# A change to a kernel

A Trainium2 kernel in raw Bass. Each change is traced through the code before it is run; then its result is given, and at the end why.

## The inputs

From the reference program:

~~~python
kernel_name = 'mk_seq_postln_d1_jaxref_r8_99b0c4'
~~~

The reference program's inputs, by name, type and shape:

~~~text
L0_attn_input_embeds: bfloat16 [8, 256, 128]
L0_attn_Wq: bfloat16 [1024, 128]
L0_attn_bq: bfloat16 [1024]
L0_attn_Wk: bfloat16 [1024, 128]
L0_attn_bk: bfloat16 [1024]
L0_attn_Wv: bfloat16 [1024, 128]
L0_attn_bv: bfloat16 [1024]
L0_attn_Wo: bfloat16 [128, 1024]
L0_attn_bo: bfloat16 [128]
L0_ffn_gate_w: float32 [128, 8]
L0_ffn_w1: float32 [8, 128, 64]
L0_ffn_b1: float32 [8, 64]
L0_ffn_w2: float32 [8, 64, 128]
L0_ffn_b2: float32 [8, 128]
~~~

## The kernel

This version passes the check below. Parts that the changes do not touch are left out, as marked.

~~~python
from contextlib import ExitStack
import concourse.bass as bass
import numpy as np
from concourse import mybir
ALU = mybir.AluOpType
ACT = mybir.ActivationFunctionType
BF16 = mybir.dt.bfloat16
F32 = mybir.dt.float32
U32 = mybir.dt.uint32
AX_X = mybir.AxisListType.X
P = 128
S = 256
HID = 128
NH = 16
DH = 64
NB = 8
TOK = NB * S
UH = 8
UNITS = NB * NH // UH
QT = S // P
EXPERTS = 8
EH = 64
NE = EXPERTS * EH // P
TC = 512
TT = TC // P
TILES = TOK // P
ROPE_BASE = 10000.0
EPS = 1e-5
EARLY = 3
M_ROW = 64
ROPE_DMAS = 8
TWO_ONES = 0x3F803F80
W_ROWS = 96
def columns(parts):
    at, first = {}, 0
    for name, width in parts:
        at[name] = (first, first + width)
        first += width
    return at, first
PACK_B, COLS_B = columns([("wv", NH * DH), ("wqk1", 2 * 4 * P), ("wqk01", 4 * P), ("cos", S), ("sin", S),
                          ("wqk00", 4 * P), ("bqk", 16), ("xT0", S), ("xT1", TOK - S), ("wo", 8 * HID),
                          ("bo", HID), ("ident", P)])
PACK_F, COLS_F = columns([("w1", EXPERTS * EH), ("gate_w", EXPERTS), ("b1", NE), ("w2", NE * HID), ("b2", HID),
                          ("expert_id", EXPERTS)])
def postln_block(nc, packed_b, packed_f, expert_of, repeated_bv, out):
    with ExitStack() as ctx:
        def sb(name, shape, dt):
            return ctx.enter_context(nc.sbuf_tensor(name, shape, dt))
        def sem(name):
            return ctx.enter_context(nc.semaphore(name))
        in_b = sb("in_b", [P, COLS_B], BF16)
        in_f = sb("in_f", [P, COLS_F], F32)
        def part_b(name):
            return in_b[:, PACK_B[name][0]:PACK_B[name][1]]
        def part_f(name):
            return in_f[:, PACK_F[name][0]:PACK_F[name][1]]
        wqk = [[part_b("wqk00"), part_b("wqk01")],
               [part_b("wqk1")[:, 0:4 * P], part_b("wqk1")[:, 4 * P:8 * P]]]
        wqk = [[w.rearrange("p (a c m) -> p a c m", a=2, m=P) for w in of_unit] for of_unit in wqk]
        wv_sb = part_b("wv")
        wo_sb = part_b("wo").rearrange("p (c d) -> p c d", d=HID)
        bo_sb = part_b("bo")[0:1, :]
        cos_sb = part_b("cos")
        sin_sb = part_b("sin")
        id_sb = part_b("ident")
        xT_sb = in_b[:, PACK_B["xT0"][0]:PACK_B["xT1"][1]]
        bqk = sb("bqk", [P, 2, 8], F32)
        bv_rep = sb("bv_rep", [P, 8, P], BF16)
        ones_row = sb("ones_row", [1, P], BF16)
        bias = sb("bias", [P, HID], F32)
        bias_r = sb("bias_r", [P, HID], F32)
        bias_p = sb("bias_p", [P, HID], BF16)
        row_share = sb("row_share", [P, P], BF16)
        raw = sb("raw", [P, 2, 2, 2, 2, S], BF16)
        by_cos = sb("by_cos", [P, 2, 2, 2, S], BF16)
        by_sin = sb("by_sin", [P, 2, 2, 2, S], BF16)
        roped = sb("roped", [P, 2, 2, 2, 2, S], BF16)
        qk = sb("qk", [P, 4, 2, 4, 2, S], BF16)
        v_sb = sb("v_sb", [P, 2, 2, NH, DH + 1], BF16)
        row_max = sb("row_max", [P, 2, 4, 2, QT], BF16)
        mT_sb = sb("mT_sb", [UH * QT, 2, P], BF16)
        probs = sb("probs", [P, 4, QT, S], BF16)
# ... lines 83 to 133 left out
        def bank(name):
            return ctx.enter_context(nc.psum_tensor(name, [P, 512], F32))
        ps_s = [bank(f"ps_s{i}") for i in range(2)]
        ps_t = [bank(f"ps_t{i}") for i in range(2)]
        ps_o = [bank(f"ps_o{i}") for i in range(2)]
        ps_m = [bank(f"ps_m{i}") for i in range(2)]
        first_banks = [ps_s[0], ps_s[1], ps_t[0], ps_t[1]]
        second_banks = [ps_s[0], ps_s[1], ps_o[0], ps_o[1]]
        in_first = sem("in_first")
        in_table = sem("in_table")
        in_second = sem("in_second")
        in_rest = sem("in_rest")
        in_late = sem("in_late")
        half_ready = sem("half_ready")
        consts_ready = sem("consts_ready")
        bv_ready = sem("bv_ready")
        bias_ready = sem("bias_ready")
        bias_read = sem("bias_read")
        bias_step = sem("bias_step")
        pad_ready = sem("pad_ready")
        pool_pad = sem("pool_pad")
        split_step = sem("split_step")
        proj_ready = sem("proj_ready")
        raw_ready = sem("raw_ready")
        sin_ready = sem("sin_ready")
        cos_ready = sem("cos_ready")
        products_ready = sem("products_ready")
        first_sin = sem("first_sin")
        rope_ready = sem("rope_ready")
        qk_in = [sem(f"qk_in{i}") for i in range(4)]
        m_in = [sem(f"m_in{i}") for i in range(2)]
        v_proj = sem("v_proj")
# ... lines 166 to 196 left out
        LN_STEPS = 4
        MT_COL = 4 * (DH + 1)
        G_STEPS = 16
        X1_TURNS = [(0, 8), (8, 4), (12, 4)]
        X1_BANK = (1, 0, 1)
        ROUTED = [(0, TILES - TT), (TILES - TT, TT)]
        PIECES = [(TT * tc, TT) for tc in range(TOK // TC - 1)] + [(TILES - TT, TT // 2), (TILES - TT // 2, TT // 2)]
        PIECE_BANKS = [ps_o[0], ps_o[1], ps_o[0], ps_o[1], ps_m[1]]
        LAST = NB - 1
        Z_STEPS = 4
        ON_POOL = 2
        def maxima_at(T, i):
            u, h = (T + 1, EARLY + i) if i < UH - EARLY else (T + 2, i - (UH - EARLY))
            return [(u, h)] if 0 <= u < UNITS else []
        def copies_in(u):
            return 16 * (ROPE_DMAS * (u // 4 + 1) + u // 4)
        block = ctx.enter_context(nc.Block())
        def need(eng, s, value):
            if isinstance(value, int) and value <= 0:
                return
            eng.wait_ge(s, value)
        def run(eng, slot):
            for T in range(1, UNITS + 1):
                slot(T, 0)
        def n(it, per_unit, units, more=0):
            return it * (4 * per_unit) + (per_unit * units + more)
        def has(T):
            return dict(attend=0 <= T < UNITS, maxima=0 <= T + 1 < UNITS, value=0 <= T + 2 < UNITS,
                        rotate=0 <= T + 3 < UNITS, project=0 <= T + 4 < UNITS, close=T in range(2, UNITS, 2),
                        out=T in range(3, UNITS, 2))
        @block.sync
        def _(sp):
            first, end = PACK_B["wqk00"][0], PACK_B["xT0"][1]
            second = PACK_B["wqk01"][0]
            sp.dma_start(in_b[:, first:end], packed_b[:, first:end]).then_inc(in_first, 16)
            sp.dma_start(in_b[:, 0:second], packed_b[:, 0:second]).then_inc(in_second, 16)
            sp.dma_start(in_b[:, end:COLS_B], packed_b[:, end:COLS_B]).then_inc(in_rest, 16)
            def maxima_row(u):
                sp.wait_ge(mT_ready, u + 1)
                if u == 0:
                    sp.wait_ge(pad_ready, 4)
                    sp.wait_ge(pool_pad, 4)
                sp.dma_start(qk[M_ROW:M_ROW + 1, u % 4, 0], mT_sb[:, u % 2, :]).then_inc(m_in[u % 2], 16)
            def clear_row(u):
                sp.wait_ge(t_ready, UH * (u - 3))
                sp.dma_start(qk[M_ROW:M_ROW + 1, u % 4, 0], qk[M_ROW + 1:M_ROW + 2, u % 4, 0]).then_inc(qk_in[u % 4], 16)
            def regroup(u, first=0, end=8):
                sp.wait_ge(rope_ready, 2 * u + 2)
                for g in range(4):
                    for half in range(2):
                        if not first <= 2 * g + half < end:
                            continue
                        sp.dma_start(qk[32 * half:32 * half + 32, u % 4, :, g],
                                     roped[32 * g:32 * g + 32, u % 2, half]).then_inc(qk_in[u % 4], 16)
            def slot(T, it):
                s = has(T)
                if s["rotate"] and T >= 1:
                    clear_row(T + 3)
                ahead = 3 if s["rotate"] and T >= 1 else 0
                if ahead:
                    regroup(T + 3, 0, ahead)
                if s["maxima"]:
                    maxima_row(T + 1)
                if s["rotate"]:
                    regroup(T + 3, ahead)
                if T == 3:
                    sp.dma_start(in_f[:], packed_f).then_inc(in_late, 16)
                    sp.dma_start(exp_of[:], expert_of).then_inc(in_late, 16)
            regroup(0)
            maxima_row(0)
            sp.dma_start(bv_rep[:], repeated_bv).then_inc(bv_ready, 16)
            regroup(1)
            sp.wait_ge(rope_ready, 6)
            for g in range(2):
                for half in range(2):
                    sp.dma_start(qk[32 * half:32 * half + 32, 2, :, g],
                                 roped[32 * g:32 * g + 32, 0, half]).then_inc(qk_in[2], 16)
            slot(0, 0)
            run(sp, slot)
            for p, (first, count) in enumerate(PIECES):
                sp.wait_ge(y_out, p + 1)
                sp.dma_start(out[:, first:first + count, :], y_sb[:, p % 2, 0:count]).then_inc(stored[p % 2], 16)
            for i in range(2):
                sp.wait_ge(stored[i], 16 * len(PIECES[i::2]))
        @block.tensor
        def _(pe):
            read_out = [None, None]
            def take(i, reader, value):
                if read_out[i] is not None:
                    pe.wait_ge(*read_out[i])
                read_out[i] = (reader, value)
            pe.wait_ge(in_first, 16)
            def project(u, g, a, bank):
                take(bank, raw_ready, 4 * u + 2 * g + a + 1)
                if u == 0 and g == 1:
                    pe.wait_ge(in_table, 16)
                tok = (u // 2) * S
                for half in range(2):
                    mm = nc.tensor.matmul(ps_m[bank][:, half * S:half * S + S], wqk[u % 2][g][:, a, half, :],
                                          xT_sb[:, tok:tok + S], start=True, stop=True)
                mm.then_inc(proj_ready, 1)
            def value(u, c, bank):
                take(bank, v_ready, 2 * u + c + 1)
                tok = (u // 2) * S + (u % 2) * P
                nc.tensor.matmul(ps_m[bank][:], xT_sb[:, tok:tok + P], wv_sb[:, c * 512:c * 512 + 512],
                                 start=True, stop=True).then_inc(v_proj, 1)
            def maxima(u, h, it):
                if h == 0 or (u, h) == (2, EARLY):
                    pe.wait_ge(qk_in[u % 4], copies_in(u))
                need(pe, max_done, n(it, UH, u, h - 1))
                for t in range(QT):
                    mm = nc.tensor.matmul(ps_s[h % 2][:, t * S:t * S + S],
                                          qk[:, u % 4, 0, h % 4, h // 4, t * P:t * P + P],
                                          qk[:, u % 4, 1, h % 4, h // 4, :], start=True, stop=True)
                mm.then_inc(s_ready, 1)
            def first_maxima(heads):
                pe.wait_ge(rope_ready, 1 + heads[0] // 4)
                if heads[0] >= 4:
                    pe.wait_ge(max_done, heads[-1] - 3)
# ... lines 316 to 325 left out
            def direct_maxima(u, heads):
                banks = second_banks if u == 1 else ps_s
                pe.wait_ge(rope_ready, 2 * u + 2)
                pe.wait_ge(max_done, UH if (u, heads[0]) == (1, 0) else UH * u + heads[-1] - len(banks) + 1)
                for t in range(QT):
                    for half in range(2):
                        for h in heads:
                            rows = roped[32 * (h % 4):32 * (h % 4) + 32]
                            mm = nc.tensor.matmul(banks[h % len(banks)][:, t * S:t * S + S],
                                                  rows[:, u % 2, half, 0, h // 4, t * P:t * P + P],
                                                  rows[:, u % 2, half, 1, h // 4, :],
                                                  start=(half == 0), stop=(half == 1))
                            if t == QT - 1 and half == 1:
                                mm.then_inc(s_ready, 1)
            def turn_maxima(u, it):
                pe.wait_ge(max_done, n(it, UH, u, UH))
                nc.tensor.transpose(ps_o[1][0:UH * QT, MT_COL:MT_COL + P // 2].bitcast(BF16),
                                    row_max[:, u % 2].rearrange("p g j t -> p (g j t)"),
                                    id_sb[:]).then_inc(mT_psum, 1)
            def scores(u, h, it):
                if h == 0:
                    need(pe, m_in[u % 2], it * 32 + 16 * (u // 2 + 1))
                if u == 0 and h == 0:
                    pe.wait_ge(max_done, UH)
                need(pe, exp_done, n(it, UH, u, h - 1))
                for c in range(QT):
                    mm = nc.tensor.matmul(ps_t[h % 2][:, c * S:c * S + S],
                                          qk[:, u % 4, 1, h % 4, h // 4, c * P:c * P + P],
                                          qk[:, u % 4, 0, h % 4, h // 4, :], start=True, stop=True)
                mm.then_inc(t_ready, 1)
            def times_v(u, h, it):
                pe.wait_ge(exp_done, n(it, UH, u, h + 1))
                if h == 0:
                    pe.wait_ge(v_ready, n(it, 2, 2 * (u // 2), 4))
                if h % 2 == 0:
                    need(pe, norm_done, n(it, 4, u, h // 2 - 1))
                if u == 0 and h in (0, 2):
                    pe.wait_ge(max_done, 2 * UH - 1 + h // 2)
                if (u, h) == (0, 2):
                    pe.wait_ge(mT_ready, 2)
                head = UH * (u % 2) + h
                for t in range(QT):
                    for c in range(QT):
                        col = (DH + 1) * (2 * (h % 2) + t)
                        mm = nc.tensor.matmul(ps_o[(h // 2) % 2][:, col:col + DH + 1],
                                              probs[:, h % 4, c, t * P:t * P + P],
                                              v_sb[:, (u // 2) % 2, c, head, :],
                                              start=(c == 0), stop=(c == QT - 1))
                mm.then_inc(pv_done, 1)
            def turn_o(b, t, it):
                take(1 - t if b != LAST else t, oT_ready[t], b + 1)
                pe.wait_ge(norm_done, n(it, 4, 2 * b, 8))
                for c in range(8):
                    mm = nc.tensor.transpose(ps_m[1 - t if b != LAST else t][:, 64 * c:64 * c + 64].bitcast(BF16),
                                             o_sb[:, b % 2, t, 2 * c:2 * c + 2, :].rearrange("p h d -> p (h d)"),
                                             id_sb[:])
                mm.then_inc(oT_psum, 1)
            def out_proj(b, it):
                take(0, ln_step, LN_STEPS * b + 4)
                for t in range(QT):
                    pe.wait_ge(oT_ready[t], b + 1)
                if b == 0:
                    pe.wait_ge(bias_step, 5)
                for t in range(QT):
                    y = ps_m[0][:, t * HID:t * HID + HID]
                    tok = b * S + t * P
                    nc.tensor.matmul(y, row_share[:], bias_p[:], start=True, stop=False)
                    nc.tensor.matmul(y, xT_sb[:, tok:tok + P], id_sb[:], start=False, stop=False)
                    for c in range(8):
                        mm = nc.tensor.matmul(y, oT_sb[:, t, c, :], wo_sb[:, c, :], start=False, stop=(c == 7))
                mm.then_inc(wo_done, 1)
            def biases():
                pe.wait_ge(bv_ready, 16)
                take(1, bias_read, 1)
                nc.tensor.matmul(ps_m[1][:, 0:HID], ones_row[:], bo_sb[:], start=True, stop=False)
                for c in range(8):
                    mm = nc.tensor.matmul(ps_m[1][:, 0:HID], bv_rep[:, c, :], wo_sb[:, c, :],
                                          start=False, stop=(c == 7))
                mm.then_inc(bias_ready, 1)
            def turn_x1(i):
                first, count = X1_TURNS[i]
                take(X1_BANK[i], x1T_ready, i + 1)
                pe.wait_ge(ln_step, LN_STEPS * ((first + count) // QT))
                for t in range(count):
                    mm = nc.tensor.transpose(ps_m[X1_BANK[i]][:, 64 * t:64 * t + 64].bitcast(BF16),
                                             x1[:, first + t, :], id_sb[:])
                mm.then_inc(x1T_psum, 1)
            def logits(r):
                take(0, g_step, G_STEPS * r + 2)
                pe.wait_ge(x1T_ready, 2 + r)
                pe.wait_ge(split_step, 5)
                first, count = ROUTED[r]
                for t in range(count):
                    for part in range(3):
                        mm = nc.tensor.matmul(ps_m[0][:, t * EXPERTS:(t + 1) * EXPERTS],
                                              x1T[:, (first + t) * P:(first + t) * P + P],
                                              g_p[:, part, :], start=(part == 0), stop=(part == 2))
                mm.then_inc(logits_ready, 1)
            def turn_weights(i):
                bank, first, count = ((0, 0, 8), (1, 8, 4), (0, 12, 4))[i]
                take(bank, wtT_ready, i + 1)
                pe.wait_ge(g_step, G_STEPS * (1 + i // 2))
                for t in range(count):
                    mm = nc.tensor.transpose(ps_m[bank][0:W_ROWS, 64 * t:64 * t + 64].bitcast(BF16),
                                             wt_p[:, first + t].rearrange("p b a e -> p (b a e)"), id_sb[:])
                mm.then_inc(wtT_psum, 1)
            def hidden(k):
                tc, c = k // NE, k % NE
                if k == 0:
                    pe.wait_ge(max_done, UNITS * UH)
                    pe.wait_ge(split_step, 10)
                if c == 0 and tc in (0, 2, 3):
                    pe.wait_ge(x1T_ready, max(tc, 1))
                need(pe, gelu_done, k - 1)
                for part in range(3):
                    mm = nc.tensor.matmul(ps_s[k % 2][:], w1_p[:, part, c * P:c * P + P],
                                          x1T[:, tc * TC:tc * TC + TC], start=(part == 0), stop=(part == 2))
                mm.then_inc(h_ready, 1)
            def spread_weights(k):
                tc, c = k // NE, k % NE
                if k == 0:
                    pe.wait_ge(exp_done, UNITS * UH)
                need(pe, hs_ready, k - 1)
                nc.tensor.matmul(ps_t[k % 2][:], exp_of[:, c, :], wtT[0:24, tc * TC:tc * TC + TC],
                                 start=True, stop=True).then_inc(w_ready, 1)
# ... lines 451 to 466 left out
            def slot(T, it):
                s = has(T)
                b = (T - 2) // 2
                def find_scores(i):
                    for u, h in maxima_at(T, i):
                        maxima(u, h, it)
# ... lines 473 to 537 left out
                if s["attend"]:
                    scores(T, 6, it)
                if s["project"] and s["out"]:
                    project(T + 4, 1, 1, 0)
                elif s["value"]:
# ... lines 543 to 546 left out
                if s["attend"]:
                    scores(T, 7, it)
                if s["project"] and s["out"]:
                    value(T + 2, 0, 1)
                    value(T + 2, 1, 0)
# ... lines 552 to 555 left out
            def first_slot():
                scores(0, 0, 0)
                scores(0, 1, 0)
                project(3, 0, 0, 1)
                project(3, 0, 1, 0)
                direct_maxima(1, [0, 1, 2, 3])
                scores(0, 2, 0)
                project(3, 1, 0, 1)
                project(3, 1, 1, 0)
                scores(0, 3, 0)
                value(2, 0, 1)
                value(2, 1, 0)
                direct_maxima(1, [4, 5])
                biases()
                scores(0, 4, 0)
                direct_maxima(1, [6, 7])
                project(4, 0, 0, 0)
                project(4, 0, 1, 1)
                times_v(0, 0, 0)
                times_v(0, 1, 0)
                scores(0, 5, 0)
                turn_maxima(1, 0)
                times_v(0, 2, 0)
                times_v(0, 3, 0)
                scores(0, 6, 0)
                direct_maxima(2, [0, 1])
                project(4, 1, 0, 0)
                times_v(0, 4, 0)
                scores(0, 7, 0)
                project(4, 1, 1, 1)
                times_v(0, 5, 0)
                direct_maxima(2, [2])
            for i in range(4):
                project(0, i // 2, i % 2, 1 - i % 2)
            pe.wait_ge(in_second, 16)
            project(1, 0, 0, 1)
            project(1, 0, 1, 0)
            first_maxima([0, 1, 2, 3])
            project(1, 1, 0, 1)
            project(1, 1, 1, 0)
            pe.wait_ge(in_rest, 16)
            project(2, 0, 0, 1)
            project(2, 0, 1, 0)
            first_maxima([4, 5])
            project(2, 1, 0, 1)
# ... lines 601 to 630 left out
        def _(act):
            first, end = PACK_B["wqk01"][0], PACK_B["sin"][1]
            act.dma_start(in_b[:, first:end], packed_b[:, first:end]).then_inc(in_table, 16)
            act.wait_ge(half_ready, 1)
            nc.scalar.copy(warm_up[:], half_b[:])
            act.wait_ge(consts_ready, 1)
            def read_proj(u, g, a, bank):
                act.wait_ge(proj_ready, 4 * u + 2 * g + a + 1)
                if g == 0 and a == 0 and 2 <= u < 5:
                    act.wait_ge(rope_ready, 2 * (u - 2) + 2)
                if g == 0 and a == 0 and u >= 5:
                    act.wait_ge(products_ready, u - 4)
                for half in range(2):
                    chunk = 4 * (u % 2) + 2 * g + half
                    last = nc.scalar.activation(raw[:, u % 2, g, a, half, :], ps_m[bank][:, half * S:half * S + S],
                                                ACT.Identity, bias=bqk[:, a, chunk:chunk + 1])
                last.then_inc(raw_ready, 1)
            def read_value(u, c, bank):
                act.wait_ge(v_proj, 2 * u + c + 1)
                nc.scalar.copy(v_sb[:, (u // 2) % 2, u % 2, UH * c:UH * c + UH, 0:DH],
                               ps_m[bank][:].rearrange("p (h d) -> p h d", d=DH)).then_inc(v_ready, 1)
            def read_oT(b):
                act.wait_ge(oT_psum, 2 * b + 1)
                nc.scalar.copy(oT_sb[:, 0].rearrange("p c s -> p (c s)"),
                               ps_m[1 if b != LAST else 0][:].bitcast(BF16)).then_inc(oT_ready[0], 1)
            def exp(u, h, it):
                act.wait_ge(t_ready, n(it, UH, u, h + 1))
                need(act, pv_done, n(it, UH, u, h - 3))
                nc.scalar.activation(probs[:, h % 4].rearrange("p c s -> p (c s)"), ps_t[h % 2][:], ACT.Exp,
                                     scale=DH ** -0.5).then_inc(exp_done, 1)
            def gate_exp(r):
                act.wait_ge(g_step, G_STEPS * r + 2)
                first, count = ROUTED[r]
                nc.scalar.activation(g_e[:, first:first + count], g_sh[:, first:first + count], ACT.Exp).then_inc(g_exp, 1)
            def read_bias():
                act.wait_ge(bias_ready, 1)
                nc.scalar.copy(bias[:], ps_m[1][:, 0:HID]).then_inc(bias_read, 1)
            def slot(T, it):
                s = has(T)
                if s["attend"]:
                    exp(T, 0, it)
                if s["project"] and not s["out"]:
                    read_proj(T + 4, 0, 0, 0)
                if s["attend"]:
                    exp(T, 1, it)
                if s["project"]:
                    read_proj(T + 4, 0, 0 if s["out"] else 1, 1)
                if s["attend"]:
                    exp(T, 2, it)
                if T == 14:
                    gate_exp(0)
                if s["project"] and not s["out"]:
                    read_proj(T + 4, 1, 0, 0)
                if s["attend"]:
                    exp(T, 3, it)
                if s["close"]:
                    read_oT((T - 2) // 2)
                elif s["project"] and s["out"]:
                    read_proj(T + 4, 0, 1, 1)
                elif s["project"]:
                    read_proj(T + 4, 1, 1, 1)
                if s["attend"]:
                    exp(T, 4, it)
                if s["attend"]:
                    exp(T, 5, it)
                if s["project"] and (s["close"] or s["out"]):
                    read_proj(T + 4, 1, 0 if s["out"] else 1, 1)
                if s["attend"]:
                    exp(T, 6, it)
                if s["project"] and s["out"]:
                    read_proj(T + 4, 1, 1, 0)
                elif s["value"]:
                    read_value(T + 2, 0, 0)
                if s["attend"]:
                    exp(T, 7, it)
                if s["project"] and s["out"]:
                    read_value(T + 2, 0, 1)
                    read_value(T + 2, 1, 0)
                elif s["value"]:
                    read_value(T + 2, 1, 1)
# ... lines 711 to 713 left out
            for c in range(4):
                read_value(c // 2, c % 2, c % 2)
            exp(0, 0, 0)
            exp(0, 1, 0)
            read_proj(3, 0, 0, 1)
            read_proj(3, 0, 1, 0)
            exp(0, 2, 0)
            read_proj(3, 1, 0, 1)
            read_proj(3, 1, 1, 0)
            exp(0, 3, 0)
            read_value(2, 0, 1)
            read_value(2, 1, 0)
            act.wait_ge(rope_ready, 6)
            for g in range(2, 4):
                for half in range(2):
                    act.dma_start(qk[32 * half:32 * half + 32, 2, :, g],
                                  roped[32 * g:32 * g + 32, 0, half]).then_inc(qk_in[2], 16)
            read_bias()
            read_proj(4, 0, 0, 0)
            read_proj(4, 0, 1, 1)
            exp(0, 4, 0)
            exp(0, 5, 0)
            exp(0, 6, 0)
            read_proj(4, 1, 0, 0)
            exp(0, 7, 0)
            read_proj(4, 1, 1, 1)
            run(act, slot)
            act.wait_ge(in_late, 2 * 16)
            for k in range(NE * TOK // TC):
                act.wait_ge(h_ready, k + 1)
                need(act, hs_ready, k - 2)
                nc.scalar.activation(hg[:, k % 3, :], ps_s[k % 2][:], ACT.Gelu,
                                     bias=b1_sb[:, k % NE:k % NE + 1]).then_inc(gelu_done, 1)
                if k == 0:
                    read_oT(LAST)
                if k == 7:
                    gate_exp(1)
        @block.gpsimd
        def _(pool):
            splits = [0]
            def step(ins):
                splits[0] += 1
                ins.then_inc(split_step, 1)
                pool.wait_ge(split_step, splits[0])
            def split(whole, rest, parts):
                step(nc.gpsimd.tensor_copy(parts(0), whole))
                step(nc.gpsimd.tensor_tensor(rest, whole, parts(0), ALU.subtract))
                step(nc.gpsimd.tensor_copy(parts(1), rest))
                step(nc.gpsimd.tensor_tensor(rest, rest, parts(1), ALU.subtract))
                step(nc.gpsimd.tensor_copy(parts(2), rest))
            def split_b2():
                low = [slice(32, 64), slice(64, 96)]
                step(nc.gpsimd.tensor_copy(b2_p[:], b2_sb[0:W_ROWS]))
                for rows in low:
                    step(nc.gpsimd.tensor_tensor(b2_r[rows], b2_sb[rows], b2_p[rows], ALU.subtract))
                    step(nc.gpsimd.tensor_copy(b2_p[rows], b2_r[rows]))
                step(nc.gpsimd.tensor_tensor(b2_r[low[1]], b2_r[low[1]], b2_p[low[1]], ALU.subtract))
                step(nc.gpsimd.tensor_copy(b2_p[low[1]], b2_r[low[1]]))
            def products(u, piece):
                g, by, table = piece // 2, (by_cos, by_sin)[piece % 2], (cos_sb, sin_sb)[piece % 2]
                if piece == 0:
                    pool.wait_ge(rope_ready, 2 * u)
                if piece % 2 == 0:
                    pool.wait_ge(raw_ready, 4 * u + piece + 2)
                last = nc.gpsimd.tensor_tensor(by[:, g].rearrange("p a h s -> p (a h) s"),
                                               raw[:, u % 2, g].rearrange("p a h s -> p (a h) s"),
                                               table[:].unsqueeze(1).broadcast_to([P, 4, S]), ALU.mult)
                if piece == 3:
                    last.then_inc(products_ready, 1)
            def inverse_deviation(b):
                pool.wait_ge(ln_step, LN_STEPS * b + 3)
                nc.gpsimd.tensor_tensor(rs1[:], ve1[:], mhalf[:, 0:QT], ALU.pow).then_inc(rs1_ready, 1)
            def route(r, k):
                first, count = ROUTED[r]
                tiles = slice(first, first + count)
                def over_experts(a):
                    return a.unsqueeze(2).broadcast_to([P, count, EXPERTS])
                pool.wait_ge(g_step, G_STEPS * r + k - 1)
                if k == 10:
                    last = nc.gpsimd.tensor_tensor(sel[:, tiles], sel0[:, tiles], sel1[:, tiles], ALU.add)
                if k == 11:
                    last = nc.gpsimd.tensor_tensor(wt[:, tiles], sel[:, tiles], over_experts(tok_w[:, tiles]), ALU.mult)
                if k == 12:
                    last = nc.gpsimd.tensor_copy(wt_p[:, tiles, :, 0, :], wt[:, tiles].unsqueeze(2).broadcast_to([P, count, 3, EXPERTS]))
                if k == 13:
                    last = nc.gpsimd.tensor_tensor(wt_r[:, tiles], wt[:, tiles], wt_p[:, tiles, 0, 0, :], ALU.subtract)
                if k == 14:
                    last = nc.gpsimd.tensor_copy(wt_p[:, tiles, :, 1, :], wt_r[:, tiles].unsqueeze(2).broadcast_to([P, count, 3, EXPERTS]))
                if k == 15:
                    last = nc.gpsimd.tensor_tensor(wt_r2[:, tiles], wt_r[:, tiles], wt_p[:, tiles, 0, 1, :], ALU.subtract)
                if k == 16:
                    last = nc.gpsimd.tensor_copy(wt_p[:, tiles, :, 2, :], wt_r2[:, tiles].unsqueeze(2).broadcast_to([P, count, 3, EXPERTS]))
                last.then_inc(g_step, 1)
            def split_bias():
                pool.wait_ge(bias_read, 1)
                nc.gpsimd.tensor_copy(bias_p[:], bias[:]).then_inc(bias_step, 1)
                pool.wait_ge(bias_step, 1)
                nc.gpsimd.tensor_tensor(bias_r[64:P], bias[64:P], bias_p[64:P], ALU.subtract).then_inc(bias_step, 1)
                pool.wait_ge(bias_step, 2)
                nc.gpsimd.tensor_copy(bias_p[64:P], bias_r[64:P]).then_inc(bias_step, 1)
                pool.wait_ge(bias_step, 3)
                nc.gpsimd.tensor_tensor(bias_r[96:P], bias_r[96:P], bias_p[96:P], ALU.subtract).then_inc(bias_step, 1)
                pool.wait_ge(bias_step, 4)
                nc.gpsimd.tensor_copy(bias_p[96:P], bias_r[96:P]).then_inc(bias_step, 1)
                pool.wait_ge(bias_step, 5)
            def slot(T, it):
                s = has(T)
                if s["out"]:
                    inverse_deviation((T - 3) // 2)
                if s["project"]:
                    for piece in range(4):
                        products(T + 4, piece)
                if T == 13:
                    pool.wait_ge(in_late, 2 * 16)
                    split(g_sb[:], g_r[:], lambda i: g_p[:, i, :])
                    split(w1_sb[:], w1_r[:], lambda i: w1_p[:, i, :])
                    split_b2()
                if T == 14:
                    for k in range(10, G_STEPS + 1):
                        route(0, k)
            for i in range(2, 4):
                q_pad, k_pad = [qk[M_ROW:P, i, a].rearrange("p g j s -> p (g j s)").bitcast(U32) for a in range(2)]
                nc.gpsimd.memset(q_pad, 0).then_inc(pool_pad, 1)
                nc.gpsimd.memset(k_pad, TWO_ONES).then_inc(pool_pad, 1)
            pool.wait_ge(in_table, 16)
            pool.wait_ge(pool_pad, 4)
            pool.wait_ge(rope_ready, 2)
            for g in range(2):
                pool.wait_ge(raw_ready, 6 + 2 * g)
                nc.gpsimd.tensor_tensor(by_sin[:, g].rearrange("p a h s -> p (a h) s"),
                                        raw[:, 1, g].rearrange("p a h s -> p (a h) s"),
                                        sin_sb[:].unsqueeze(1).broadcast_to([P, 4, S]), ALU.mult).then_inc(first_sin, 1)
            for piece in range(4):
                products(3, piece)
            slot(0, 0)
            split_bias()
            run(pool, slot)
            inverse_deviation(LAST)
            for p, (first, count) in enumerate(PIECES):
                pool.wait_ge(z_step, Z_STEPS * (p + 1))
                nc.gpsimd.tensor_tensor(rs2[:, p % 2, 0:count], ve2[:, p % 2, 0:count], mhalf[:, 0:count],
                                        ALU.pow).then_inc(rs2_ready, 1)
                if p < ON_POOL:
                    pool.wait_ge(rs2_ready, p + 1)
                    need(pool, stored[p % 2], 16 * (p // 2))
                    for t in range(count):
                        last = nc.gpsimd.tensor_scalar(y_sb[:, p % 2, t, :], z[:, p % 2, t, :], mv2[:, p % 2, t, 0:1],
                                                       rs2[:, p % 2, t:t + 1], ALU.subtract, ALU.mult)
                    last.then_inc(y_out, 1)
        @block.vector
        def _(dve):
# ... lines 865 to 871 left out
            def pads(i):
                q_pad, k_pad = [qk[M_ROW:P, i, a].rearrange("p g j s -> p (g j s)").bitcast(U32) for a in range(2)]
                nc.vector.memset(q_pad, 0).then_inc(pad_ready, 1)
                nc.vector.memset(k_pad, TWO_ONES).then_inc(pad_ready, 1)
# ... lines 876 to 880 left out
            def products(u, gs, by, table, done):
                dve.wait_ge(raw_ready, 4 * u + 2 * gs.stop)
                by_rows = by[:, gs].rearrange("p g a h s -> p (g a h) s")
                nc.vector.tensor_tensor(by_rows, raw[:, u % 2, gs].rearrange("p g a h s -> p (g a h) s"),
                                        table[:].unsqueeze(1).broadcast_to([P, 4 * (gs.stop - gs.start), S]),
                                        ALU.mult).then_inc(done, 1)
            def rotate(u, gs, half):
                r = roped[:, u % 2, half, :, gs, :].rearrange("p a g s -> p g a s")
                c, s = by_cos[:, gs, :, half, :], by_sin[:, gs, :, 1 - half, :]
                return nc.vector.tensor_tensor(r, c, s, (ALU.subtract, ALU.add)[half])
            def rope_first(g):
                products(0, slice(g, g + 1), by_cos, cos_sb, cos_ready)
                products(0, slice(g, g + 1), by_sin, sin_sb, sin_ready)
                dve.wait_ge(cos_ready, g + 1)
                dve.wait_ge(sin_ready, g + 1)
                rotate(0, slice(g, g + 1), 0)
                rotate(0, slice(g, g + 1), 1).then_inc(rope_ready, 1)
            def rope(u, k):
                both = slice(0, 2)
                if k == 0:
                    dve.wait_ge(rope_ready, 2 * u)
                    products(u, both, by_cos, cos_sb, cos_ready)
                if k == 1 and u == 2:
                    products(u, both, by_sin, sin_sb, sin_ready)
                if k == 2:
                    if u < 3:
                        dve.wait_ge(cos_ready, u + 2)
                    if u == 1:
                        dve.wait_ge(first_sin, 2)
                    elif u == 2:
                        dve.wait_ge(sin_ready, 3)
                    else:
                        dve.wait_ge(products_ready, u - 2)
                    if u >= 2:
                        dve.wait_ge(qk_in[(u - 2) % 4], copies_in(u - 2))
                    rotate(u, both, 0).then_inc(rope_ready, 1)
                if k == 3:
                    rotate(u, both, 1).then_inc(rope_ready, 1)
            def row_maxima(u, h, it):
                dve.wait_ge(s_ready, n(it, UH, u, h + 1))
                if h == 0:
                    need(dve, mT_psum, n(it, 1, u - 2, 1))
                of_head = (first_banks[h % 4], second_banks[h % 4])[u] if u < 2 else ps_s[h % 2]
                nc.vector.tensor_reduce(row_max[:, u % 2, h % 4, h // 4, :], of_head[:].rearrange("p (t s) -> p t s", s=S),
                                        AX_X, ALU.max, negate=True).then_inc(max_done, 1)
            def read_mT(u, it):
                dve.wait_ge(mT_psum, n(it, 1, u, 1))
                w = 16 * ((u - 2) // 2 + 1)
                need(dve, m_in[u % 2], it * 32 + w)
                nc.vector.tensor_copy(mT_sb[:, u % 2, :],
                                      ps_o[1][0:UH * QT, MT_COL:MT_COL + P // 2].bitcast(BF16)).then_inc(mT_ready, 1)
            def invert_sums(u, pair, it):
                dve.wait_ge(pv_done, n(it, UH, u, 2 * pair + 2))
                o = ps_o[pair % 2][:, 0:4 * (DH + 1)].rearrange("p (k d) -> p k d", d=DH + 1)
                nc.vector.reciprocal(r_sum[:, pair % 2, :], o[:, :, DH]).then_inc(sum_inv, 1)
            def normalise(u, pair, it):
                o = ps_o[pair % 2][:, 0:4 * (DH + 1)].rearrange("p (k d) -> p k d", d=DH + 1)
                dve.wait_ge(sum_inv, n(it, 4, u, pair + 1))
                b = u // 2
                head = UH * (u % 2) + 2 * pair
                nc.vector.tensor_tensor(
                    o_sb[:, b % 2, :, head:head + 2, :].rearrange("p t h d -> p h t d"),
                    o[:, :, 0:DH].rearrange("p (h t) d -> p h t d", t=QT),
                    r_sum[:, pair % 2, :].rearrange("p (h t) -> p h t", t=QT).unsqueeze(3).broadcast_to([P, 2, QT, DH]),
                    ALU.mult).then_inc(norm_done, 1)
            def ln_one(b, k):
                if k == 1:
                    dve.wait_ge(wo_done, b + 1)
                    for t in range(QT):
                        last = nc.vector.bn_stats(st1[:, t, :], ps_m[0][:, t * HID:t * HID + HID])
                if k == 2:
                    dve.wait_ge(ln_step, LN_STEPS * b + 1)
                    for t in range(QT):
                        last = nc.vector.bn_aggr(mv1[:, t, :], st1[:, t, :])
                if k == 3:
                    dve.wait_ge(ln_step, LN_STEPS * b + 2)
                    for t in range(QT):
                        last = nc.vector.tensor_scalar(ve1[:, t:t + 1], mv1[:, t, 1:2], EPS, None, ALU.add)
                if k == 4:
                    dve.wait_ge(rs1_ready, b + 1)
                    for t in range(QT):
                        last = nc.vector.tensor_scalar(x1[:, QT * b + t, :], ps_m[0][:, t * HID:t * HID + HID],
                                                       mv1[:, t, 0:1], rs1[:, t:t + 1], ALU.subtract, ALU.mult)
                last.then_inc(ln_step, 1)
            def read_oT(b):
                dve.wait_ge(oT_psum, 2 * b + 2)
                nc.vector.tensor_copy(oT_sb[:, 1].rearrange("p c s -> p (c s)"),
                                      ps_m[0 if b != LAST else 1][:].bitcast(BF16)).then_inc(oT_ready[1], 1)
            def read_x1T(i):
                first, count = X1_TURNS[i]
                dve.wait_ge(x1T_psum, i + 1)
                nc.vector.tensor_copy(x1T[:, first * P:(first + count) * P],
                                      ps_m[X1_BANK[i]][:, 0:64 * count].bitcast(BF16)).then_inc(x1T_ready, 1)
            def route(r, k):
                first, count = ROUTED[r]
                tiles = slice(first, first + count)
                def over_experts(a):
                    return a.unsqueeze(2).broadcast_to([P, count, EXPERTS])
# ... lines 979 to 1025 left out
            def read_weights(i):
                bank, first, count = ((0, 0, 8), (1, 8, 4), (0, 12, 4))[i]
                dve.wait_ge(wtT_psum, i + 1)
                nc.vector.tensor_copy(wtT[:, first * P:(first + count) * P],
                                      ps_m[bank][0:W_ROWS, 0:64 * count].bitcast(BF16)).then_inc(wtT_ready, 1)
            def slot(T, it):
                s = has(T)
                b = (T - 2) // 2
                def find_maxima(i):
                    for u, h in maxima_at(T, i):
                        row_maxima(u, h, it)
# ... lines 1037 to 1041 left out
                    invert_sums(T - 1, 3, it)
                if s["out"]:
                    ln_one((T - 3) // 2, 1)
                if T == 14:
                    route(0, 1)
                    route(0, 2)
                find_maxima(2)
                if T >= 1:
                    normalise(T - 1, 3, it)
                if s["out"]:
                    ln_one((T - 3) // 2, 2)
                    ln_one((T - 3) // 2, 3)
                if s["rotate"]:
                    rope(T + 3, 2)
                    rope(T + 3, 3)
                if T == 13:
                    read_x1T(0)
                find_maxima(3)
                if s["out"]:
                    ln_one((T - 3) // 2, 4)
                if T == 15:
                    read_weights(0)
                if T == 14:
                    route(0, 3)
                if T == 14:
                    route(0, 4)
                if s["attend"]:
                    invert_sums(T, 0, it)
                find_maxima(4)
                if s["attend"]:
                    normalise(T, 0, it)
                if T == 13:
                    read_x1T(1)
                if s["close"]:
                    read_oT(b)
                if T == 15:
                    read_weights(1)
                find_maxima(5)
                if T == 14:
                    route(0, 5)
                    route(0, 6)
                if s["maxima"]:
                    read_mT(T + 1, it)
                if s["attend"]:
# ... lines 1086 to 1100 left out
            for h in range(UH):
                row_maxima(0, h, 0)
            read_mT(0, 0)
            for k in range(4):
                rope(1, k)
            for k in range(4):
                rope(2, k)
            for h in range(UH):
                row_maxima(1, h, 0)
            read_mT(1, 0)
            invert_sums(0, 0, 0)
            normalise(0, 0, 0)
            row_maxima(2, 0, 0)
            row_maxima(2, 1, 0)
            rope(3, 2)
            rope(3, 3)
            invert_sums(0, 1, 0)
            normalise(0, 1, 0)
            row_maxima(2, 2, 0)
            invert_sums(0, 2, 0)
            run(dve, slot)
            def weigh(k):
                tc, c = k // NE, k % NE
                dve.wait_ge(w_ready, k + 1)
                dve.wait_ge(gelu_done, k + 1)
                need(dve, y_ready, tc - 1)
                nc.vector.tensor_tensor(hs[:, tc % 2, c, :], hg[:, k % 3, :], ps_t[k % 2][:],
                                        ALU.mult).then_inc(hs_ready, 1)
            def residual(p):
                first, count = PIECES[p]
                dve.wait_ge(y_ready, p + 1)
                need(dve, y_out, p - 1)
                y = PIECE_BANKS[p][:, 0:count * HID].rearrange("p (t d) -> p t d", d=HID)
                nc.vector.tensor_tensor(z[:, p % 2, 0:count], y, x1[:, first:first + count, :], ALU.add).then_inc(z_step, 1)
            def moments(p):
                count = PIECES[p][1]
                dve.wait_ge(z_step, Z_STEPS * p + 1)
                for t in range(count):
                    last = nc.vector.bn_stats(st2[:, t, :], z[:, p % 2, t, :])
                last.then_inc(z_step, 1)
                dve.wait_ge(z_step, Z_STEPS * p + 2)
                for t in range(count):
                    last = nc.vector.bn_aggr(mv2[:, p % 2, t, :], st2[:, t, :])
                last.then_inc(z_step, 1)
                dve.wait_ge(z_step, Z_STEPS * p + 3)
                nc.vector.tensor_scalar(ve2[:, p % 2, 0:count], mv2[:, p % 2, 0:count, 1], EPS, None, ALU.add).then_inc(z_step, 1)
            def normed(p):
                dve.wait_ge(rs2_ready, p + 1)
                need(dve, stored[p % 2], 16 * (p // 2))
                for t in range(PIECES[p][1]):
                    last = nc.vector.tensor_scalar(y_sb[:, p % 2, t, :], z[:, p % 2, t, :], mv2[:, p % 2, t, 0:1],
                                                   rs2[:, p % 2, t:t + 1], ALU.subtract, ALU.mult)
                last.then_inc(y_out, 1)
# ... lines 1154 to 1181 left out
def kernel(L0_attn_input_embeds, L0_attn_Wq, L0_attn_bq, L0_attn_Wk, L0_attn_bk, L0_attn_Wv, L0_attn_bv,
# ... lines 1183 to 1188 left out
    def by_half(w):
        w = np.asarray(w)
        w = w.reshape(4, 4, 2, 32, -1).transpose(4, 0, 2, 1, 3)
        return np.ascontiguousarray(w.reshape(w.shape[0], 8, P))
    inv_freq = (1.0 / ROPE_BASE ** (np.arange(0, DH, 2, dtype=np.float32) / np.float32(DH))).astype(np.float32)
    angle = np.arange(S, dtype=np.float32)[None, :] * np.tile(inv_freq, 4)[:, None]
# ... lines 1195 to 1222 left out
    parts_f = {
# ... lines 1224 to 1228 left out
        "expert_id": np.tile(np.arange(EXPERTS, dtype=np.float32), (P, 1)),
# ... lines 1230 to 1237 left out
    args = {k: nc.dram_tensor(f"in_{k}", v.shape, mybir.dt.from_np(v.dtype), kind="ExternalInput").ap()
            for k, v in arrays.items()}
    out = nc.dram_tensor("out", (P, TILES, HID), F32, kind="ExternalOutput").ap()
# ... lines 1241 to 1245 left out
~~~

## The check

Each version is built for the chip and then run in the instruction-level simulator with its race detector on. The run must end, and the outputs must be finite and agree with the reference within bounds. A version can fail by a data race, a semaphore race, a deadlock, NaN or inf, wrong values, a read of memory that it has not written, or a refusal by the build. The simulator fills memory that was never written with NaN and refuses most reads of bytes that still belong to an earlier tile.

## Change 1, to the kernel above

~~~diff
--- before.py
+++ after.py
@@ -67,7 +67,6 @@
         bqk = sb("bqk", [P, 2, 8], F32)
         bv_rep = sb("bv_rep", [P, 8, P], BF16)
         ones_row = sb("ones_row", [1, P], BF16)
-        bias = sb("bias", [P, HID], F32)
         bias_r = sb("bias_r", [P, HID], F32)
         bias_p = sb("bias_p", [P, HID], BF16)
         row_share = sb("row_share", [P, P], BF16)
@@ -148,7 +147,6 @@
         consts_ready = sem("consts_ready")
         bv_ready = sem("bv_ready")
         bias_ready = sem("bias_ready")
-        bias_read = sem("bias_read")
         bias_step = sem("bias_step")
         pad_ready = sem("pad_ready")
         pool_pad = sem("pool_pad")
@@ -266,11 +264,7 @@
             maxima_row(0)
             sp.dma_start(bv_rep[:], repeated_bv).then_inc(bv_ready, 16)
             regroup(1)
-            sp.wait_ge(rope_ready, 6)
-            for g in range(2):
-                for half in range(2):
-                    sp.dma_start(qk[32 * half:32 * half + 32, 2, :, g],
-                                 roped[32 * g:32 * g + 32, 0, half]).then_inc(qk_in[2], 16)
+            regroup(2)
             slot(0, 0)
             run(sp, slot)
             for p, (first, count) in enumerate(PIECES):
@@ -385,7 +379,7 @@
                 for t in range(QT):
                     pe.wait_ge(oT_ready[t], b + 1)
                 if b == 0:
-                    pe.wait_ge(bias_step, 5)
+                    pe.wait_ge(bias_step, 4)
                 for t in range(QT):
                     y = ps_m[0][:, t * HID:t * HID + HID]
                     tok = b * S + t * P
@@ -396,7 +390,7 @@
                 mm.then_inc(wo_done, 1)
             def biases():
                 pe.wait_ge(bv_ready, 16)
-                take(1, bias_read, 1)
+                take(1, bias_step, 3)
                 nc.tensor.matmul(ps_m[1][:, 0:HID], ones_row[:], bo_sb[:], start=True, stop=False)
                 for c in range(8):
                     mm = nc.tensor.matmul(ps_m[1][:, 0:HID], bv_rep[:, c, :], wo_sb[:, c, :],
@@ -566,7 +560,6 @@
                 value(2, 0, 1)
                 value(2, 1, 0)
                 direct_maxima(1, [4, 5])
-                biases()
                 scores(0, 4, 0)
                 direct_maxima(1, [6, 7])
                 project(4, 0, 0, 0)
@@ -585,6 +578,7 @@
                 project(4, 1, 1, 1)
                 times_v(0, 5, 0)
                 direct_maxima(2, [2])
+                biases()
             for i in range(4):
                 project(0, i // 2, i % 2, 1 - i % 2)
             pe.wait_ge(in_second, 16)
@@ -662,9 +656,6 @@
                 act.wait_ge(g_step, G_STEPS * r + 2)
                 first, count = ROUTED[r]
                 nc.scalar.activation(g_e[:, first:first + count], g_sh[:, first:first + count], ACT.Exp).then_inc(g_exp, 1)
-            def read_bias():
-                act.wait_ge(bias_ready, 1)
-                nc.scalar.copy(bias[:], ps_m[1][:, 0:HID]).then_inc(bias_read, 1)
             def slot(T, it):
                 s = has(T)
                 if s["attend"]:
@@ -723,12 +714,6 @@
             exp(0, 3, 0)
             read_value(2, 0, 1)
             read_value(2, 1, 0)
-            act.wait_ge(rope_ready, 6)
-            for g in range(2, 4):
-                for half in range(2):
-                    act.dma_start(qk[32 * half:32 * half + 32, 2, :, g],
-                                  roped[32 * g:32 * g + 32, 0, half]).then_inc(qk_in[2], 16)
-            read_bias()
             read_proj(4, 0, 0, 0)
             read_proj(4, 0, 1, 1)
             exp(0, 4, 0)
@@ -804,18 +789,11 @@
                 if k == 16:
                     last = nc.gpsimd.tensor_copy(wt_p[:, tiles, :, 2, :], wt_r2[:, tiles].unsqueeze(2).broadcast_to([P, count, 3, EXPERTS]))
                 last.then_inc(g_step, 1)
-            def split_bias():
-                pool.wait_ge(bias_read, 1)
-                nc.gpsimd.tensor_copy(bias_p[:], bias[:]).then_inc(bias_step, 1)
-                pool.wait_ge(bias_step, 1)
-                nc.gpsimd.tensor_tensor(bias_r[64:P], bias[64:P], bias_p[64:P], ALU.subtract).then_inc(bias_step, 1)
-                pool.wait_ge(bias_step, 2)
-                nc.gpsimd.tensor_copy(bias_p[64:P], bias_r[64:P]).then_inc(bias_step, 1)
+            def third_part():
+                pool.wait_ge(products_ready, 2)
                 pool.wait_ge(bias_step, 3)
-                nc.gpsimd.tensor_tensor(bias_r[96:P], bias_r[96:P], bias_p[96:P], ALU.subtract).then_inc(bias_step, 1)
+                nc.gpsimd.tensor_tensor(bias_p[96:P], bias_r[96:P], bias_p[96:P], ALU.subtract).then_inc(bias_step, 1)
                 pool.wait_ge(bias_step, 4)
-                nc.gpsimd.tensor_copy(bias_p[96:P], bias_r[96:P]).then_inc(bias_step, 1)
-                pool.wait_ge(bias_step, 5)
             def slot(T, it):
                 s = has(T)
                 if s["out"]:
@@ -846,7 +824,7 @@
             for piece in range(4):
                 products(3, piece)
             slot(0, 0)
-            split_bias()
+            third_part()
             run(pool, slot)
             inverse_deviation(LAST)
             for p, (first, count) in enumerate(PIECES):
@@ -943,6 +921,14 @@
                     o[:, :, 0:DH].rearrange("p (h t) d -> p h t d", t=QT),
                     r_sum[:, pair % 2, :].rearrange("p (h t) -> p h t", t=QT).unsqueeze(3).broadcast_to([P, 2, QT, DH]),
                     ALU.mult).then_inc(norm_done, 1)
+            def split_bias():
+                whole = ps_m[1][:, 0:HID]
+                dve.wait_ge(bias_ready, 1)
+                nc.vector.tensor_copy(bias_p[:], whole).then_inc(bias_step, 1)
+                dve.wait_ge(bias_step, 1)
+                nc.vector.tensor_tensor(bias_r[64:P], whole[64:P], bias_p[64:P], ALU.subtract).then_inc(bias_step, 1)
+                dve.wait_ge(bias_step, 2)
+                nc.vector.tensor_tensor(bias_p[64:P], whole[64:P], bias_p[64:P], ALU.subtract).then_inc(bias_step, 1)
             def ln_one(b, k):
                 if k == 1:
                     dve.wait_ge(wo_done, b + 1)
@@ -1051,7 +1037,7 @@
                 if s["out"]:
                     ln_one((T - 3) // 2, 2)
                     ln_one((T - 3) // 2, 3)
-                if s["rotate"]:
+                if s["rotate"] and T > 2:
                     rope(T + 3, 2)
                     rope(T + 3, 3)
                 if T == 13:
@@ -1070,6 +1056,9 @@
                 find_maxima(4)
                 if s["attend"]:
                     normalise(T, 0, it)
+                if T in (1, 2):
+                    rope(T + 3, 2)
+                    rope(T + 3, 3)
                 if T == 13:
                     read_x1T(1)
                 if s["close"]:
@@ -1110,14 +1099,15 @@
             read_mT(1, 0)
             invert_sums(0, 0, 0)
             normalise(0, 0, 0)
+            rope(3, 2)
+            rope(3, 3)
             row_maxima(2, 0, 0)
             row_maxima(2, 1, 0)
-            rope(3, 2)
-            rope(3, 3)
             invert_sums(0, 1, 0)
             normalise(0, 1, 0)
             row_maxima(2, 2, 0)
             invert_sums(0, 2, 0)
+            split_bias()
             run(dve, slot)
             def weigh(k):
                 tc, c = k // NE, k % NE
~~~

### Trace

1. The diff, in order.
 - `bias` and `bias_read` are removed.
 - SP: four DMAs become `regroup(2)` (`qk[:, 2]`, `roped[:, 0]`, `qk_in[2]`).
 - PE: `out_proj` waits for `bias_step` 4. `biases` records reader (`bias_step`, 3) for `ps_m[1]` and moves to the end of `first_slot`.
 - ACT: `read_bias` and four DMAs go.
 - Pool: `split_bias` becomes `third_part` (`bias_r`, `bias_p`, partitions 96 to 127).
 - DVE: a new `split_bias` reads `ps_m[1]`. `rope(3, 2..3)` moves ahead of two maxima; `rope(4)` and `rope(5)` move later in slots 1 and 2.

2. Removed names. The printed uses of `bias` and `bias_read` were `read_bias`, the old `split_bias` and `take(1, bias_read, 1)`, all replaced. Parts of slot, kernel, first_maxima and experts_out are left out; no printed line still needs either name.

3. `regroup(2)`: is the DMA count still right? It waits `rope_ready` 6, as both removed blocks did. With first=0 and end=8 it issues 4*2 = 8 DMAs, each adding 16, so `qk_in[2]` reaches 128. `copies_in(2)` = 16*(8*1+0) = 128. Destinations cover g 0 to 3 and both halves, reading `roped[32*g.., 2 % 2 = 0, half]`, the slices that SP and ACT used between them. The later reader `maxima(2, 3)` waits for 128. Complete.

4. Can SP stall in the new order? SP waits for DVE's `rope(2)`, which needs `sin_ready` 3, `cos_ready` 4 and `qk_in[0]` 128 from `regroup(0)`, already issued. SP made the same wait before. `slot(0, 0)` then takes `maxima_row(1)` (`mT_ready` 2) and `regroup(3)` (`rope_ready` 8), neither needed by `rope(2)`. No cycle.

5. `biases` and bank `ps_m[1]`. Does PE overwrite something unread? The previous taker of bank 1 is now `project(4, 1, 1, 1)`, recording `raw_ready` 4*4+2+1+1 = 20, so `biases` waits for ACT's `read_proj(4, 1, 1, 1)`. Without `biases` in the middle, `project(4, 0, 1, 1)` follows `value(2, 0, 1)`, recorded as `v_ready` 5; ACT posts it in `read_value(2, 0, 1)`. ACT's sequence with `read_bias` cut still matches PE: project(4,0,0,0), (4,0,1,1), (4,1,0,0), (4,1,1,1). The operands `bo_sb` and `wo_sb` lie behind `in_rest`, waited earlier; `bv_rep` behind `bv_ready` 16.

6. Can the next bank 1 matmul meet DVE's reads? The next `take(1, ...)` waits `bias_step` 3, posted by the third DVE instruction, the last to read `whole`. ACT's bank 1 read finished before `biases`, and DVE starts on `bias_ready` 1. The Trainium skill's PSUM page says two engines on one bank and quadrant collide; here each pair is ordered by a semaphore on the finishing instruction.

7. The arithmetic. DVE writes `bias_p[0:128]` = bf16(b). After `bias_step` 1 it writes `bias_r[64:128]` = b - hi in fp32; after 2 it overwrites `bias_p[64:128]` with bf16(b - hi). Input and output of that last instruction coincide element for element, and the second instruction's read of the old `bias_p` is closed by the wait for 2. Pool then writes `bias_p[96:128]` = (b - hi) - mid. Rows 0 to 63 hold hi, 64 to 95 mid, 96 to 127 low, matching the old code. The old code rounded the same differences, so `row_share` still fits.

8. Legality. Each DVE instruction has at most one PSUM input; the SBUF operand starts at partition 64, like the PSUM one. Outputs go to SBUF, so the PSUM write-width rule is not touched. There are not two SBUF inputs in different quadrants. Pool's operands are all SBUF, at partition 96; GpSimd never sees `ps_m`. Subtractions with mixed fp32 and bf16 inputs were already used by Pool's `split`; no accumulation is added.

9. `bias_step` as a shared semaphore: can Pool's increment satisfy a DVE wait early? DVE raises 1, 2, 3, waiting for 1 and 2 between; Pool raises 4 only after seeing 3. PE's wait for 3 therefore implies DVE's third write, and 4 implies Pool's. Each value has one meaning. `products_ready` 2 is Pool's own, from `products(3)` and `products(4)`, both issued before `third_part`.

10. Does DVE's `split_bias` block a predecessor of `biases`? Before it PE needs `direct_maxima(2, [2])`: `max_done` 16+2-2+1 = 17, from `row_maxima(2, 0)`, earlier on DVE. `times_v(0, 4)` needs `norm_done` 1, also earlier. `times_v(0, 5)` needs `exp_done` 6. ACT's `exp(0, 7)` needs `pv_done` 4, produced by `times_v(0, 3)`. `read_proj(4, 0, 0, 0)` needs `rope_ready` 6. Pool reaches `third_part` after `products(4)`, needing `rope_ready` 8, raised before `split_bias`. No cycle.

11. `rope(3)` earlier: does it overwrite `roped[:, 1]` while `direct_maxima(1, ...)` reads it? DVE has done `row_maxima(1, 0..7)`, the last waiting `s_ready` 16, so those matmuls are complete. The DMA readers are closed by `qk_in[1]` 128. `products_ready` 1 comes from `products(3)`, needing `rope_ready` 6 and `raw_ready` 16, independent of `row_maxima(2, 0)`. `direct_maxima(2, [2])` only waits longer.

12. `rope(4)` at T=1 now follows `normalise(1, 0)`. It writes `roped[:, 0]`, last read by `direct_maxima(2, [0, 1, 2])` (DVE saw `s_ready` 19) and by `regroup(2)` (`qk_in[2]` 128). Does anything before `normalise(1, 0)` require `rope_ready` 10? Pool's `products(5)` does, and SP's `regroup(4)`, which precedes `maxima_row(2)`. But `maxima_row(2)` needs `mT_ready` 3, from `read_mT(2)`, later on DVE in either version. `read_proj(5)` needs only `products_ready` 1, and `maxima(3, 0)` needs `regroup(3)`. At T=2 `maxima(4, 0)` needs `regroup(4)`, after T=1.

13. `rope(5)` at T=2 needs `products_ready` 3, from Pool's slot 1, past `third_part` and so `bias_step` 3, which DVE posted before `run`. It needs `qk_in[3]` 128; the next increment there, `clear_row(7)` at T=4, follows `maxima_row(3)`, which waits on `read_mT(3)`, after this rope. `read_proj(6)` needs `products_ready` 2. From T=3 on, `T > 2` keeps the old place; T=12 remains the last with `rotate`. Parts of PE's slot are left out, so the exact place of `times_v(1, 1)` is not seen, though no printed dependency on `rope(4)` precedes it.

14. Weighing. No fault stands on the printed lines. The riskiest new access is DVE's direct read of `ps_m[1]`, closed ahead by `raw_ready` 20 and `bias_ready` 1 and behind by `take(1, bias_step, 3)`. The remaining doubt is a cycle through the unprinted slot lines around the delayed ropes. The forecast is that the version passes.

Verdict before the run: it passes the check (chance of passing: 90 in 100).

### Result

The version passed the check. It also gave the right result on a Trainium2 chip.

## Why change 1 passed

A near version failed with a data race:

~~~text
RaceCondition: Serialization hazard (Pool instruction with Q7 core 6 reading SBUF partitions 96-111 then Pool instruction with Q7 core 0 reading SBUF partitions 96-111): the earlier instruction is Pool instruction #19 and engine Pool is only synchronized with Pool instructions through #15 when the current instruction issues; two Q7 cores both reading, or both writing, the same 16 SBUF partitions at the same time can corrupt data and hang the Pool engine (seen on trn2 hardware). Make the Pool engine wait for the earlier instruction's completion before it issues the current one.
Earlier instruction:
[cut]
~~~

From that version to this one:

~~~diff
--- before.py
+++ after.py
@@ -791,4 +791,5 @@
                 last.then_inc(g_step, 1)
             def third_part():
+                pool.wait_ge(products_ready, 2)
                 pool.wait_ge(bias_step, 3)
                 nc.gpsimd.tensor_tensor(bias_p[96:P], bias_r[96:P], bias_p[96:P], ALU.subtract).then_inc(bias_step, 1)
~~~

The place most easily broken is Pool's new `third_part`. It runs on `bias_p[96:P]` and `bias_r[96:P]`, so its Q7 core 0 handles partitions 96 to 111. The `products` instructions in `slot(0, 0)` start at partition 0, so there core 6 handles those partitions. The line `pool.wait_ge(products_ready, 2)` keeps them apart: only `products(4, 3)` raises that semaphore to 2.

The near version lacked only that line. Its message names core 6 and then core 0 reading partitions 96-111, earlier instruction #19, with Pool synchronized through #15. The instructions are not printed. Likely #19 is `products(4, 3)` and #15 is `products(3, 3)`: DVE's `rope(3, 2)` waits for `products_ready` 1 before `split_bias` posts `bias_step` 3, which carries `products(3)` to Pool but nothing of `products(4)`.

The deciding rule comes from the message: two cores must not both read, or both write, the same 16 partitions at once. The GPSIMD page adds that consecutive Pool instructions are no barrier between cores.

In the kernel before the change, the full-width copy into `bias_p[:]` kept the start-0 core map, and `pool.wait_ge(bias_step, 1)` followed it before the start-64 subtract. The closing wait for `bias_step` 4 guards the later start-0 `products`; its removal was not run.

The trace in hindsight. The forecast was right. The trace reached the pass without its main risk: step 9 took `products_ready` 2 only as "Pool's own, from `products(3)` and `products(4)`" and did not ask why Pool waits on its own work. Step 8 noted the start at partition 96 but drew nothing from it about the core map. The recounted values stand: `qk_in[2]` 128, `raw_ready` 20, `max_done` 17, `s_ready` 19, `rope_ready` 8.

The pass settles the doubt left in step 13: no cycle through the unprinted slot lines arose in this build and simulation, and the chip run also gave the right result.

To carry over. When a GpSimd instruction on a partial partition range follows one starting at another partition, check that Pool waits for the earlier one's completion: cores count from the start partition, so even two reads of the same 16 partitions can collide.
